# A change to a kernel

A Trainium2 kernel in Tile. Each change is traced through the code before it is run; then its result is given, and at the end why.

## The inputs

From the reference program:

~~~python
kernel_name = 'mk_decoder_postln_d4_seqx_r8_1b4884'
~~~

The reference program's inputs, by name, type and shape:

~~~text
x: float32 [128, 64, 128]
ctx_1024: float32 [128, 64, 128]
mask_BxS2_ik0: int32 [128, 64]
mask_Bx1xSxS2_bk0: bool [128, 1, 64, 64]
L0_attn_gate_w: float32 [128, 8]
L0_attn_gate_b: float32 [8]
L0_attn_w1: float32 [8, 128, 512]
L0_attn_b1: float32 [8, 512]
L0_attn_w2: float32 [8, 512, 128]
L0_attn_b2: float32 [8, 128]
L0_xattn_Wq: float32 [128, 128]
L0_xattn_bq: float32 [128]
L0_xattn_Wk: float32 [128, 128]
L0_xattn_bk: float32 [128]
L0_xattn_Wv: float32 [128, 128]
L0_xattn_bv: float32 [128]
L0_ffn_W1: float32 [512, 128]
L0_ffn_b1: float32 [512]
L0_ffn_W2: float32 [128, 512]
L0_ffn_b2: float32 [128]
L1_attn_Wq: float32 [128, 128]
L1_attn_Wk: float32 [128, 128]
L1_attn_Wv: float32 [128, 128]
L1_attn_Wo: float32 [128, 128]
L1_attn_lambda_q1: float32 [8]
L1_attn_lambda_k1: float32 [8]
L1_attn_lambda_q2: float32 [8]
L1_attn_lambda_k2: float32 [8]
L1_xattn_W_q: float32 [128, 128]
L1_xattn_W_k: float32 [128, 128]
L1_xattn_W_v: float32 [128, 128]
L1_xattn_b_v: float32 [128]
L1_xattn_W_o: float32 [128, 128]
L1_xattn_b_o: float32 [128]
L1_ffn_router_w: float32 [32, 128]
L1_ffn_router_b: float32 [32]
L1_ffn_weights1: float32 [32, 128, 32]
L1_ffn_bias1: float32 [32, 32]
L1_ffn_weights2: float32 [32, 32, 128]
L1_ffn_bias2: float32 [32, 128]
L2_attn_Wq: float32 [128, 128]
L2_attn_Wk: float32 [64, 128]
L2_attn_Wv: float32 [64, 128]
L2_attn_Wo: float32 [128, 128]
L2_attn_bo: float32 [128]
L2_xattn_q_w: float32 [128, 128]
L2_xattn_q_b: float32 [128]
L2_xattn_k_w: float32 [128, 128]
L2_xattn_k_b: float32 [128]
L2_xattn_v_w: float32 [128, 128]
L2_xattn_v_b: float32 [128]
L2_ffn_dw_kernel: float32 [128, 1, 3]
L2_ffn_dw_bias: float32 [128]
L2_ffn_pw_w: float32 [128, 128]
L2_ffn_pw_b: float32 [128]
L2_ffn_router_w: float32 [8, 128]
L2_ffn_router_b: float32 [8]
L2_ffn_expert_w: float32 [8, 128, 128]
L2_ffn_expert_b: float32 [8, 128]
L2_ffn_out_w: float32 [128, 128]
L2_ffn_out_b: float32 [128]
L2_ffn_norm_w: float32 [128]
L2_ffn_ff_down_w: float32 [32, 128]
L2_ffn_ff_down_b: float32 [32]
L2_ffn_ff_up_w: float32 [128, 32]
L2_ffn_ff_up_b: float32 [128]
L3_attn_W_qkva: float32 [384, 128]
L3_attn_gamma: float32 [128]
L3_xattn_Wq: float32 [128, 128]
L3_xattn_bq: float32 [128]
L3_xattn_Wk: float32 [128, 128]
L3_xattn_bk: float32 [128]
L3_xattn_Wv: float32 [128, 128]
L3_xattn_bv: float32 [128]
L3_xattn_Wo: float32 [128, 128]
L3_xattn_bo: float32 [128]
L3_ffn_wg: float32 [128, 8]
L3_ffn_W1: float32 [8, 128, 512]
L3_ffn_b1: float32 [8, 512]
L3_ffn_W2: float32 [8, 512, 128]
L3_ffn_b2: float32 [8, 128]
~~~

## The kernel

This version passes the check below. Parts that the changes do not touch are left out, as marked.

~~~python
import math
from contextlib import ExitStack
import numpy as np
import concourse.bass as bass
import concourse.tile as tile
from concourse import mybir
from concourse.masks import make_identity
from concourse._compat import with_exitstack
F32 = mybir.dt.float32
BF16 = mybir.dt.bfloat16
I32 = mybir.dt.int32
U8 = mybir.dt.uint8
AF = mybir.ActivationFunctionType
ALU = mybir.AluOpType
AX = mybir.AxisListType
PSUM = bass.MemoryType.PSUM
DRAM = bass.MemoryType.DRAM
P = 128
B, S, D = 128, 64, 128
NTOK = B * S
TPC = 4
CT = TPC * P
BPC = CT // S
NC = NTOK // CT
H, HD = 16, 8
FF, FK = 512, 4
E8, E32 = 8, 32
CAP = int(NTOK / E8 * 1.25) + 1
RT = 11
RP = -(-CAP // RT)
RCAP = RT * RP
LAMBDA_INIT = 0.8 - 0.6 * math.exp(-0.3 * 1)
LN_EPS = 1e-5
NEG = -1e30
SELBIG = float(2.0**100)
RSQRT_SEED = 1597463007.0
SPACES = {
    "wts": (8 * P, 3), "tab": (1024, 2), "h": (8 * 512, 2), "e": (2048, 2),
    "xT": (512, 2), "r": (512, 3), "qT": (512, 2), "kT": (BPC * (S + 2), 2), "o": (512, 2), "oT": (512, 2),
    "tmp": (512, 2), "t1": (256, 2), "ye": (512, 2),
}
LAYER_WEIGHTS = ["l0x", "l0f", "l1a", "l1x", "l1f", "l2a", "l2x", "l2f", "l3a", "l3x"]
def _rope_tables():
    f32 = np.float32
    inv = (1.0 / 10000.0 ** (np.arange(0, HD, 2, dtype=f32) / f32(HD))).astype(f32)
    pos = np.arange(S, dtype=f32)
    freqs = np.repeat(pos[:, None] * inv[None, :], 2, axis=-1)
    sv = ((np.arange(0, HD, 2, dtype=f32) + f32(0.4 * HD)) / f32(1.4 * HD)).astype(f32)
    power = (pos - S // 2) / f32(512.0)
    sc = (sv[None, :] ** power[:, None]).astype(f32)
    sc = np.concatenate([sc, sc], axis=-1)
    c, s = np.cos(freqs), np.sin(freqs)
    rows = [np.tile(t.T, (H, 1)) for t in (c * sc, s * sc, c * (1.0 / sc), s * (1.0 / sc))]
    return np.stack(rows, 1).astype(f32)
def _constants():
    f32 = np.float32
    p = np.arange(P)
    q, par = p % S, p // S
    k = np.arange(S)
    out = {}
    hmask = (p[:, None] // HD % 4 == np.arange(4)[None]).astype(f32)
    vm2 = (par[:, None] == np.arange(2)[None]).astype(f32)
    rev8 = np.broadcast_to(E8 - np.arange(E8), (P, E8)).astype(f32)
    rev32 = np.broadcast_to(E32 - np.arange(E32), (P, E32)).astype(f32)
    iota8 = np.broadcast_to(np.arange(E8), (P, E8)).astype(f32)
    out["small"] = np.concatenate([hmask, vm2, rev8, rev32, iota8], 1)
    g, r = p // 32, p % 32
    at = r[:, None] + 32 * np.arange(2)[None]
    idh = (at[:, :, None] == k).astype(f32)
    keep = (k < at[:, :, None]) | ((at[:, :, None] == 0) & (k == 0))
    causal = np.where(keep, 0.0, NEG).astype(f32)
    slopes = 2.0 ** -(4 * g[:, None] + np.arange(4)[None] + 1.0)
    dist = np.abs(at[:, :, None] - k)
    alibi = -dist[:, :, None, :] * slopes[:, None, :, None]
    neg = -(r[:, None] % 16 == np.arange(16)[None]).astype(f32)
    one = (r[:, None] == np.arange(32)[None]).astype(f32)
    out["half"] = np.concatenate([idh.reshape(P, -1), causal.reshape(P, -1), alibi.reshape(P, -1).astype(f32), neg, one], 1)
    out["rope"] = _rope_tables()
    rot = np.zeros((P, P), f32)
    rot[np.arange(1, P, 2), np.arange(0, P, 2)] = -1.0
    rot[np.arange(0, P, 2), np.arange(1, P, 2)] = 1.0
    tri = (p[:, None] < p[None]).astype(f32)
    out["sq"] = np.stack([rot, tri, np.ones((P, P), f32)], 1)
    sel = np.zeros((P, 8, P), f32)
    for j in range(8):
        for e in range(4):
            sel[4 * j + e, j, 32 * e : 32 * e + 32] = SELBIG
    out["sel"] = sel
    return out
_SMALL = {}
_o = 0
for _n, _w in (("hmask", 4), ("vm2", 2), ("rev8", 8), ("rev32", 32), ("iota8", 8)):
    _SMALL[_n] = (_o, _o + _w)
    _o += _w
def _square(w):
    return w.reshape(P, -1, P)
def _tall(w):
    return w.reshape(-1, P, P).transpose(1, 0, 2)
_WEIGHTS = {
    "l0x": lambda i: [_square(i[f"L0_xattn_W{n}"]) for n in "qkv"],
    "l0f": lambda i: [_square(i["L0_ffn_W1"].T), _tall(i["L0_ffn_W2"].T)],
    "l1a": lambda i: [_square(i[f"L1_attn_W{n}"].T) for n in "qkvo"] + [_square(i["L1_attn_Wq"]), _square(i["L1_attn_Wk"])],
    "l1x": lambda i: [_square(i[f"L1_xattn_W_{n}"]) for n in "qkvo"],
    "l1f": lambda i: [
        _square(i["L1_ffn_weights1"].transpose(1, 0, 2).reshape(P, E32 * 32)),
        _tall(i["L1_ffn_weights2"].reshape(E32 * 32, D)),
    ],
    "l2a": lambda i: [_square(i["L2_attn_Wq"].T)]
    + [_square(np.repeat(i[f"L2_attn_W{n}"].reshape(8, HD, D), 2, axis=0).reshape(P, D).T) for n in "kv"]
    + [_square(i["L2_attn_Wo"].T)],
    "l2x": lambda i: [_square(i[f"L2_xattn_{n}_w"].T) for n in "qkv"],
    "l2f": lambda i: [
        _square(i["L2_ffn_pw_w"].T),
        i["L2_ffn_expert_w"].transpose(2, 0, 1),
        _square(i["L2_ffn_out_w"].T),
        np.pad(i["L2_ffn_ff_up_w"].T, ((0, P - 32), (0, 0)))[:, None, :],
    ],
    "l3a": lambda i: [_square(i["L3_attn_W_qkva"].T)],
    "l3x": lambda i: [_square(i[f"L3_xattn_W{n}"]) for n in "qkvo"],
}
_NBLOCKS = {"l0x": 3, "l0f": 8, "l1a": 6, "l1x": 4, "l1f": 16, "l2a": 4, "l2x": 3, "l2f": 11, "l3a": 3, "l3x": 4}
_COLS = [
    ("l0b1", 32, lambda i: i["L0_attn_b1"].reshape(32, P).T),
    ("l3b1", 32, lambda i: i["L3_ffn_b1"].reshape(32, P).T),
    ("l0xbq", 1, lambda i: i["L0_xattn_bq"][:, None]),
    ("l0xbk", 1, lambda i: i["L0_xattn_bk"][:, None]),
    ("l0fb1", 4, lambda i: i["L0_ffn_b1"].reshape(4, P).T),
    ("l1xbv", 1, lambda i: i["L1_xattn_b_v"][:, None]),
    ("l1fb1", 8, lambda i: i["L1_ffn_bias1"].reshape(8, P).T),
    ("l2xbq", 1, lambda i: i["L2_xattn_q_b"][:, None]),
    ("l2xbk", 1, lambda i: i["L2_xattn_k_b"][:, None]),
    ("dw", 3, lambda i: i["L2_ffn_dw_kernel"].reshape(P, 3)),
# ... lines 133 to 146 left out
_ROWS = [
# ... lines 148 to 161 left out
_ROW_WIDTH = {"gateb": 8, "l1frb": 32, "l2frb": 8, "lam": 32}
def _spans(names_widths):
    at, o = {}, 0
    for n, w in names_widths:
        at[n] = (o, o + w)
        o += w
    return at, o
_COL_AT, _NCOL = _spans([(n, w) for n, w, _ in _COLS])
_ROW_AT, _NROW = _spans([(n, _ROW_WIDTH.get(n, P)) for n, _ in _ROWS])
def _laid_out(i):
    out = {
# ... lines 173 to 175 left out
        "amask": i["mask_Bx1xSxS2_bk0"].reshape(NTOK, S),
        "l0w1": i["L0_attn_w1"], "l0w2": i["L0_attn_w2"], "l0b2": i["L0_attn_b2"], "l1b2": i["L1_ffn_bias2"],
        "l3w1": i["L3_ffn_W1"], "l3w2": i["L3_ffn_W2"], "l3b2": i["L3_ffn_b2"].reshape(1, E8 * D),
        "cols": np.concatenate([f(i) for _, _, f in _COLS], 1),
# ... lines 180 to 186 left out
def tile_decoder(ctx: ExitStack, tc: tile.TileContext, a, out):
    nc = tc.nc
    const = ctx.enter_context(tc.tile_pool(name="const", bufs=1))
    slots = ctx.enter_context(tc.tile_pool(name="slots", bufs=1))
    space = ctx.enter_context(tc.tile_pool(name="space", bufs=2))
    sm = ctx.enter_context(tc.tile_pool(name="sm", bufs=2))
    psA = ctx.enter_context(tc.tile_pool(name="psA", bufs=5, space=PSUM))
    psB = ctx.enter_context(tc.tile_pool(name="psB", bufs=3, space=PSUM))
    dram = ctx.enter_context(tc.tile_pool(name="dram", bufs=1, space=DRAM))
    mm = nc.tensor.matmul
    V, A, G = nc.vector, nc.scalar, nc.gpsimd
    x_in = a["x"].rearrange("(c t p) d -> c p t d", t=TPC, p=P)
    c_in = a["ctx"].rearrange("(c t p) d -> c p t d", t=TPC, p=P)
    out_v = out.rearrange("(c t p) d -> c p t d", t=TPC, p=P)
    def resident(name, shape, src, eng=None):
        t = const.tile(shape, F32, tag=name, name=name)
        (eng or nc.sync).dma_start(out=t, in_=src)
        return t
    def work(tag, shape=(P, 512), name=None, dt=F32):
        width, bufs = SPACES[tag]
        t = space.tile([P, width], F32, tag=tag, name=name or tag, bufs=bufs)
        n = math.prod(shape[1:])
        t = t if dt == F32 else t.bitcast(dt)
        t = t[: shape[0], :n]
        if len(shape) > 2:
            ax = "abcd"[: len(shape) - 1]
            t = t.rearrange(f"p ({' '.join(ax)}) -> p {' '.join(ax)}", **dict(zip(ax[1:], shape[2:])))
        return t
    X = [const.tile([P, TPC, D], F32, tag=f"x{c}", name=f"x{c}") for c in range(NC)]
    nc.sync.dma_start(out=X[0], in_=x_in[0])
    cols = resident("cols", [P, _NCOL], a["cols"])
    rows = resident("rows", [P, _NROW], a["rows"].to_broadcast([P, _NROW]), nc.scalar)
    small = resident("small", [P, _o], a["c_small"], nc.scalar)
    def slot(n, shape, name):
        return slots.tile(list(shape), F32, tag=f"slot{n}", name=name)
    def load_experts(which, eng):
        t1, t2 = [], []
        for e in range(E8):
            t1.append(slot(2 * e, (P, FF), f"{which}_w1_{e}"))
            t2.append(slot(2 * e + 1, (P, FK, D), f"{which}_w2_{e}"))
            nc.sync.dma_start(out=t1[e], in_=a[f"{which}w1"][e])
            eng.dma_start(out=t2[e], in_=a[f"{which}w2"][e].rearrange("(k p) d -> p k d", p=P))
        return t1, t2
    experts0 = load_experts("l0", nc.scalar)
    for c in range(1, NC):
        nc.sync.dma_start(out=X[c], in_=x_in[c])
    sq = resident("sq", [P, 3, P], a["c_sq"], nc.scalar)
    rope = resident("rope", [P, 4, S], a["c_rope"], nc.scalar)
    W = {}
    def load_weights(n):
        if 0 < n < 11:
            name = LAYER_WEIGHTS[n - 1]
            parts = []
            for o in range(0, _NBLOCKS[name], 8):
                k = min(8, _NBLOCKS[name] - o)
                parts.append(work("wts", (P, k, P), f"w_{name}{o}"))
                nc.sync.dma_start(out=parts[-1], in_=a["w_" + name][:, o : o + k, :])
            W[n] = parts[0] if len(parts) == 1 else parts
    def table(name, shape, src):
        t = work("tab", shape, name)
        nc.sync.dma_start(out=t, in_=src)
        return t
    def col(n):
        return cols[:, _COL_AT[n][0] : _COL_AT[n][1]]
    def row(n):
        return rows[:, _ROW_AT[n][0] : _ROW_AT[n][1]]
    def sc(n):
        return small[:, _SMALL[n][0] : _SMALL[n][1]]
    ident = const.tile([P, P], F32, tag="ident", name="ident")
    make_identity(nc, ident)
    def bank(name):
        return psB.tile([P, 512], F32, tag="m", name=name)
    def wide(name):
        return psA.tile([P, 512], F32, tag="s", name=name)
    def transposed(src, name, bias=None, scale=None, pad=False):
        ps = bank(f"{name}_ps")
        for t in range(TPC):
            nc.tensor.transpose(ps[:, t * P : (t + 1) * P], src[:, t, :], ident)
        dst = work(name)
        if bias is not None:
            A.activation(dst, ps, AF.Identity, bias=bias)
        elif scale is not None:
            A.activation(dst, ps, AF.Identity, scale=scale)
        else:
            A.copy(dst, ps)
        return dst
    def rsqrt(v, n, name):
        y = sm.tile([P, n], F32, tag=f"rsy{n}", name=f"{name}_y")
        u = sm.tile([P, n], F32, tag=f"rsu{n}", name=f"{name}_u")
        b = sm.tile([P, n], I32, tag=f"rsb{n}", name=f"{name}_b")
        V.tensor_single_scalar(b, v.bitcast(I32), 1, ALU.logical_shift_right)
        V.tensor_scalar(y.bitcast(I32), b, -1.0, RSQRT_SEED, ALU.mult, ALU.add)
        for _ in range(3):
            V.tensor_tensor(u, y, y, ALU.mult)
            V.scalar_tensor_tensor(u, u, -0.5, v, ALU.mult, ALU.mult)
            V.scalar_tensor_tensor(y, u, 1.5, y, ALU.add, ALU.mult)
        return y
    def layernorm(c, r, store=False):
        st = sm.tile([P, TPC, 6], F32, tag="lnst", name="lnst")
        mv = sm.tile([P, TPC, 2], F32, tag="lnmv", name="lnmv")
        for t in range(TPC):
            V.bn_stats(st[:, t, :], r[:, t, :])
        for t in range(TPC):
            V.bn_aggr(mv[:, t, :], st[:, t, :])
        v = sm.tile([P, TPC], F32, tag="lnv", name="lnv")
        V.tensor_scalar(v, mv[:, :, 1], LN_EPS, None, ALU.add)
        y = rsqrt(v, TPC, "ln")
        for t in range(TPC):
            G.tensor_scalar(X[c][:, t, :], r[:, t, :], mv[:, t, 0:1], y[:, t : t + 1], ALU.subtract, ALU.mult)
        if store:
            nc.sync.dma_start(out=out_v[c], in_=X[c])
    def with_bias(c, name):
        xb = work("r", (P, TPC, D), "xb")
        G.tensor_tensor(xb, X[c], row(name)[:, None, :].to_broadcast([P, TPC, D]), ALU.add)
        return xb
    def add_norm(c, y, base=None):
        r = work("r", (P, TPC, D)) if base is None else base
        V.tensor_tensor(r, y.rearrange("p (t d) -> p t d", t=TPC), X[c] if base is None else base, ALU.add)
        layernorm(c, r)
    def pipelined(items, first, second):
        state = None
        for i in items:
            new = first(i)
            if state is not None:
                second(*state)
            state = (i, new)
        second(*state)
    def first_of(l, n, revn, shape, name, s=None, oh=None):
        m = sm.tile([*shape, 1], F32, tag=f"fo_m{shape[1]}_{n}", name=f"{name}_m")
        full = [*shape, n]
        V.tensor_reduce(m[:, :, 0], l, AX.X, ALU.max)
        if s is None:
            s = sm.tile(full, F32, tag=f"fo_s{shape[1]}_{n}", name=f"{name}_s")
            oh = sm.tile(full, F32, tag=f"fo_o{shape[1]}_{n}", name=f"{name}_o", bufs=4)
        V.tensor_tensor(s, l, m.to_broadcast(full), ALU.is_equal)
        V.tensor_tensor(s, s, sc(revn)[:, None, :].to_broadcast(full), ALU.mult)
        k = sm.tile([*shape, 1], F32, tag=f"fo_k{shape[1]}_{n}", name=f"{name}_k")
        V.tensor_reduce(k[:, :, 0], s, AX.X, ALU.max)
        V.tensor_tensor(oh, s, k.to_broadcast(full), ALU.is_equal)
        return oh, m
    def logits(srcT, w, n, bias, name, l=None):
        ps = bank(f"{name}_ps")
        for t in range(TPC):
            mm(ps[:, t * n : (t + 1) * n], srcT[:, t * P : (t + 1) * P], w, start=True, stop=True)
        if l is None:
            l = sm.tile([P, TPC, n], F32, tag=f"lg{n}", name=name)
        v = ps[:, : TPC * n].rearrange("p (t e) -> p t e", t=TPC)
        V.tensor_tensor(l, v, bias[:, None, :].to_broadcast([P, TPC, n]), ALU.add)
        return l
    def top2(l, name):
# ... lines 337 to 340 left out
        d = sm.tile([P, TPC, 1], F32, tag="t2d", name=f"{name}_d")
        V.tensor_tensor(d, m1, m2, ALU.subtract)
        p = sm.tile([P, 2, TPC, 1], F32, tag="t2p", name=f"{name}_p")
        A.activation(p[:, 0], d, AF.Sigmoid)
        A.activation(p[:, 1], d, AF.Sigmoid, scale=-1.0)
        w = sm.tile(full, F32, tag="t2w", name=f"{name}_w")
# ... lines 347 to 350 left out
    def moe_top2():
        t1, t2 = experts0
        b2 = work("tab", (32, TPC, D), "b2blk")
# ... lines 354 to 356 left out
        st = {}
        def begin(c):
            xT = transposed(X[c], "xT")
            ew = top2(logits(xT, col("gatew"), E8, row("gateb"), "lg"), "t2")
            ps = bank("ewT_ps")
            nc.tensor.transpose(ps[:32, :P], ew.rearrange("p t e -> p (t e)"), ident)
            ewT = work("t1", (32, P), "ewT")
            V.tensor_copy(ewT, ps[:32, :P])
            y0 = bank("y0")
            mm(y0, ewT, b2.rearrange("p t d -> p (t d)"), start=True, stop=True)
            acc = work("r", (P, TPC, D))
            V.tensor_tensor(acc, y0.rearrange("p (t d) -> p t d", t=TPC), X[c], ALU.add)
            st[c] = (xT, ew, acc)
        def hidden(ce):
            c, e = ce
            if e == 0:
                begin(c)
            xT = st[c][0]
            hT = work("h", (P, FK, 512), "hT")
            for k in range(0, FK, 2):
                ps = [wide("h_ps") for _ in range(2)]
                for j in range(2):
                    mm(ps[j], t1[e][:, (k + j) * P : (k + j + 1) * P], xT, start=True, stop=True)
                for j in range(2):
                    n = e * FK + k + j
                    A.activation(hT[:, k + j, :], ps[j], AF.Gelu_apprx_tanh, bias=col("l0b1")[:, n : n + 1])
            return hT
        def output(ce, hT):
            c, e = ce
            _, ew, acc = st[c]
            y = bank("y")
            for t in range(TPC):
                for k in range(FK):
                    mm(y[:, t * P : (t + 1) * P], hT[:, k, t * P : (t + 1) * P], t2[e][:, k, :], start=(k == 0), stop=(k == FK - 1))
            for t in range(TPC):
                V.scalar_tensor_tensor(acc[:, t, :], y[:, t * P : (t + 1) * P], ew[:, t, e : e + 1], acc[:, t, :], ALU.mult, ALU.add)
            if e == E8 - 1:
                layernorm(c, acc)
        pipelined([(c, e) for c in range(NC) for e in range(E8)], hidden, output)
    CTX = [None] * NC
    def load_context():
        for g in range(0, NC, 8):
            t = work("h", (P, 8 * TPC, D), "cin")
            for c in range(8):
                nc.sync.dma_start(out=t[:, c * TPC : (c + 1) * TPC, :], in_=c_in[g + c])
            for c in range(8):
                ps = bank("ctx_ps")
                for k in range(TPC):
                    nc.tensor.transpose(ps[:, k * P : (k + 1) * P], t[:, c * TPC + k, :], ident)
                CTX[g + c] = slot(g + c, (P, 512), f"ctx{g + c}")
                (A.copy if c % 2 else V.tensor_copy)(CTX[g + c], ps)
    def projected(w, srcT, name, bias=None):
        ps = bank(f"{name}_ps")
        mm(ps, w, srcT, start=True, stop=True)
        t = work(name)
        if bias is None:
            A.copy(t, ps)
        else:
            A.activation(t, ps, AF.Identity, bias=bias)
        return t
    def xattn_single():
        w = W[1]
        scale = 1.0 / math.sqrt(D)
        def scores(c):
# ... lines 421 to 424 left out
            s = psA.tile([P, TPC, S], F32, tag="s", name="s1_ps")
# ... lines 426 to 438 left out
            m = sm.tile([P, TPC, 1], F32, tag="m1", name="m1")
# ... lines 440 to 443 left out
            den = sm.tile([P, TPC], F32, tag="den1", name="den1")
            V.tensor_reduce(den, e, AX.X, ALU.add)
            V.reciprocal(den, den)
            return e, vz, den, xb
        def values(c, state):
            e, vz, den, xb = state
            ps = bank("p1_ps")
# ... lines 451 to 467 left out
    def ffn_ternary():
        w = W[2]
        wt = work("tab", (P, 2, FK, P), "tern")
        for n in range(2):
            src = w[:, 4 * n : 4 * n + 4, :].rearrange("p k m -> p (k m)")
            t = work("tmp", (P, 512), "absw")
            s = sm.tile([P, 1], F32, tag="terns", name="terns")
# ... lines 475 to 486 left out
            V.tensor_tensor(df, df, src, ALU.add)
        def hidden(c):
            xT = transposed(X[c], "xT")
            xb = with_bias(c, "l0fb2")
            hT = work("h", (P, FK, 512), "hT")
            for k in range(0, FK, 2):
                ps = [wide("h_ps") for _ in range(2)]
                for j in range(2):
                    mm(ps[j], wt[:, 0, k + j, :], xT, start=True, stop=True)
                for j in range(2):
                    A.activation(hT[:, k + j, :], ps[j], AF.Gelu, bias=col("l0fb1")[:, k + j : k + j + 1])
            return hT, xb
        def output(c, state):
            hT, xb = state
            y = bank("y")
            for t in range(TPC):
                for k in range(FK):
                    mm(y[:, t * P : (t + 1) * P], hT[:, k, t * P : (t + 1) * P], wt[:, 1, k, :], start=(k == 0), stop=(k == FK - 1))
            add_norm(c, y, xb)
        pipelined(range(NC), hidden, output)
    half = const.tile([P, 816], BF16, tag="half", name="half")
# ... lines 508 to 511 left out
    sel = const.tile([P, 16, S], BF16, tag="hsel", name="hsel")
    V.tensor_copy(sel, half[:, 768:784, None].to_broadcast([P, 16, S]))
    identh = const.tile([P, P], BF16, tag="identh", name="identh")
    V.tensor_copy(identh, ident)
    VX = [const.tile([P, BPC * 8 * 34], F32, tag=f"vx{n}", name=f"vx{n}") for n in range(2)]
    def rows32(t, g):
        return t[32 * g : 32 * g + 32]
    def mha(prepare, wv, finish, mask=None, diff=False):
# ... lines 520 to 522 left out
        st = {}
# ... lines 524 to 528 left out
        def expanded(x, n, eb):
            for h in range(4):
                mine = sc("hmask")[:, h : h + 1]
                dst = eb[:, n, h, :]
                if h < 2:
                    A.activation(dst, x, AF.Identity, scale=mine)
                else:
                    (G if h == 2 else V).tensor_scalar(dst, x, mine, None, ALU.mult)
        def load(c):
            st[c] = {}
            st[c]["steps"] = prepare(c, st[c])
        def project(c):
            s = st[c]
            s["eb"] = work("h", (P, 2, 4, 512), "eb")
            for n in range(2):
                x = s["steps"](n)
                s["qk"[n]] = x
                expanded(x, n, s["eb"])
# ... lines 547 to 565 left out
        def scores(c, hf):
            s = st[c]
            if hf == 0:
                s["m"] = sm.tile([P, 4, TPC, 4], F32, tag="m64", name="m64")
# ... lines 570 to 587 left out
        def maxima(c):
            s = st[c]
            m = s["m"].rearrange("p g t h -> p g (t h)")
            hl = sm.tile([P, 4, 2, 16], BF16, tag="hl", name="hl")
            V.tensor_copy(hl[:, :, 0, :], m)
            V.tensor_tensor(hl[:, :, 1, :], m, hl[:, :, 0, :], ALU.subtract)
            ps = bank("mT_ps").bitcast(BF16)[:, :P]
            nc.tensor.transpose(ps, hl.rearrange("p g n t -> p (g n t)"), identh)
            s["mT"] = sm.tile([P, P], BF16, tag="mT", name="mT")
            A.copy(s["mT"], ps)
# ... lines 598 to 625 left out
        def values(c, hf):
# ... lines 627 to 633 left out
            for u0 in range(0, 2, n_t):
# ... lines 635 to 643 left out
                rc = sm.tile([P, 8 * n_t, 2], F32, tag=f"rc{n_t}", name="rc")
# ... lines 645 to 647 left out
                if diff:
                    V.tensor_scalar(rc[:, :, 1], rc[:, :, 1], nlam, None, ALU.mult)
                    d = s["tmp"][:, u0]
                    V.tensor_tensor(d, src, rc[:, :, :, None].to_broadcast([P, 8, 2, dh]), ALU.mult)
                    G.tensor_tensor(o[:, t, :].rearrange("p (n d) -> p n d", n=8), d[:, :, 0, :], d[:, :, 1, :], ALU.add)
                else:
                    dst = o[:, t : t + 2, :].rearrange("p t (n i d) -> p (t n) i d", n=8, i=2)
                    V.tensor_tensor(dst, src, rc[:, :, :, None].to_broadcast([P, 16, 2, dh]), ALU.mult)
        nlam = lam_neg() if diff else None
        on = range(NC)
        for c in range(-2, NC + 1):
            last = finish(c - 1, st[c - 1]) if c - 1 in on else iter(())
            if c in on:
                weights(c, 0)
# ... lines 662 to 679 left out
            if c + 1 in on:
                maxima(c + 1)
            st.pop(c - 1, None)
    def out_projected(c, o, wo, bv=None, base=None):
        oT = transposed(o, "oT", bias=bv)
        yield
        y = bank("y")
        for t in range(TPC):
            mm(y[:, t * P : (t + 1) * P], oT[:, t * P : (t + 1) * P], wo, start=True, stop=True)
        add_norm(c, y, base() if base else None)
    def lam_neg():
        t = sm.tile([P, 2, HD], F32, tag="lamt", name="lamt")
        s = const.tile([P, 2], F32, tag="lams", name="lams")
        l = row("lam").rearrange("p (s n d) -> p s n d", s=2, n=2)
        V.tensor_tensor(t, l[:, 0], l[:, 1], ALU.mult)
        V.tensor_reduce(s, t, AX.X, ALU.add)
        A.activation(s, s, AF.Exp)
        n = const.tile([P, 1], F32, tag="nlam", name="nlam")
        V.tensor_tensor(n, s[:, 1:2], s[:, 0:1], ALU.subtract)
        V.tensor_scalar(n, n, -LAMBDA_INIT, None, ALU.add)
        return n
    def attn_diff():
        w = W[3]
        ps = bank("rot_ps")
        rot = work("tab", (P, 2, P), "wrot")
        for n in range(2):
            mm(ps[:, n * P : (n + 1) * P], w[:, 4 + n, :], sq[:, 0, :], start=True, stop=True)
        V.tensor_copy(rot, ps[:, : 2 * P].rearrange("p (n m) -> p n m", n=2))
        def rotated(xT, n):
            name = "qk"[n] + "T"
            full = [P, BPC, S]
            t = []
            for k, wk in enumerate((w[:, n, :], rot[:, n, :])):
                ps = bank(f"{name}_ps{k}")
                mm(ps, wk, xT, start=True, stop=True)
                d = work("tmp" if k else name, full, f"{name}{k}")
                V.tensor_tensor(d, ps.rearrange("p (b s) -> p b s", b=BPC), rope[:, 2 * n + k, None, :].to_broadcast(full), ALU.mult)
                t.append(d)
            G.tensor_tensor(t[0], t[0], t[1], ALU.add)
            return t[0].rearrange("p b s -> p (b s)")
        def prepare(c, s):
            xT = s["src"] = transposed(X[c], "xT")
            return lambda n: rotated(xT, n)
        def finish(c, s_):
            o = s_["o"]
            s = work("tmp", (P, TPC, D), "sq")
            V.tensor_tensor(s, o, o, ALU.mult)
            ms = sm.tile([P, TPC * 8], F32, tag="ms32", name="ms32")
            V.tensor_reduce(ms, s.rearrange("p t (h d) -> p (t h) d", h=8), AX.X, ALU.add)
            V.tensor_scalar(ms, ms, 1.0 / 16, 1e-5, ALU.mult, ALU.add)
            y = rsqrt(ms, TPC * 8, "rms")
            V.tensor_scalar(y, y, 1.0 - LAMBDA_INIT, None, ALU.mult)
            ov = o.rearrange("p t (h d) -> p (t h) d", h=8)
            V.tensor_tensor(ov, ov, y[:, :, None].to_broadcast([P, TPC * 8, 16]), ALU.mult)
            yield from out_projected(c, o, w[:, 3, :])
        mha(prepare, w[:, 2, :], finish, diff=True)
    def cross(w, bq, bk):
        def prepare(c, s):
            xT = transposed(X[c], "xT")
            s["src"] = CTX[c]
            return lambda n: (
                projected(w[:, 1, :], CTX[c], "kT", None if bk is None else col(bk)) if n
                else projected(w[:, 0, :], xT, "qT", None if bq is None else col(bq))
            )
        return prepare
    def everywhere(keys, other=False):
        def add(c, hf, s, t):
            for h in range(2):
                rows = idh[:, h, :]
                for x in range(2):
                    for g in range(4):
                        q = slice(x * S, (x + 1) * S)
                        if s:
                            k = rows32(keys, g)[:, h]
                            if not other:
                                mm(s[g][q], rows32(rows, g), k.to_broadcast([32, 8, S]), start=False, stop=(h == 1), skip_group_check=True)
                            else:
                                for u in range(2):
                                    mm(s[g][q, u * 256 : (u + 1) * 256], rows32(rows, g), k.rearrange("p h k -> p (h k)"), start=False, stop=(h == 1), skip_group_check=True)
                        elif not other:
                            mm(t[g][q], rows32(keys, g)[:, h, 0, :], rows32(rows, g)[:, None, :].to_broadcast([32, 8, S]), start=False, stop=False, skip_group_check=True)
                        else:
                            for u in range(2):
                                k = rows32(keys, g)[:, h, x::2, None, :].to_broadcast([32, 2, 2, S])
                                mm(t[g][q, u * 256 : (u + 1) * 256], rows32(rows, g), k, start=False, stop=False, skip_group_check=True)
        return add
    def xattn_causal():
        w = W[4]
        mha(
            cross(w, None, None), w[:, 2, :],
            lambda c, s: out_projected(c, s["o"], w[:, 3, :], bv=col("l1xbv"), base=lambda: with_bias(c, "l1xbo")),
            mask=everywhere(half[:, 128:256].rearrange("p (n h k) -> p n h k", n=2, h=1)),
        )
    def attn_alibi():
        w = W[6]
        def prepare(c, s):
            xT = s["src"] = transposed(X[c], "xT")
            return lambda n: projected(w[:, n, :], xT, "qk"[n] + "T")
        mha(
            prepare, w[:, 2, :],
            lambda c, s: out_projected(c, s["o"], w[:, 3, :], base=lambda: with_bias(c, "l2abo")),
            mask=everywhere(half[:, 256:768].rearrange("p (n h k) -> p n h k", n=2, h=4), other=True),
        )
    def xattn_padded():
        pi = work("tab", (P, 4, S), "padi", I32)
        for g in range(4):
            nc.sync.dma_start(out=pi[32 * g : 32 * g + 32], in_=a["kpad"].rearrange("(n r) k -> r n k", n=4))
        pad = sm.tile([P, 4, S], BF16, tag="padb", name="padb", bufs=1)
        V.tensor_scalar(pad, pi, 0.0, NEG, ALU.is_gt, ALU.mult)
        one = work("tab", (P, 32, S // 2), "oneb").bitcast(BF16).rearrange("p a b -> p (a b)").rearrange("p (r k) -> p r k", r=32)
        V.tensor_copy(one, half[:, 784:816, None].to_broadcast([P, 32, S]))
        def mask(c, hf, s, t):
            for u in range(2):
                for j in range(2):
                    b = BPC * c + 4 * hf + 2 * u + j
                    if s:
                        for g in range(4):
                            mm(
                                s[g][j * S : (j + 1) * S, u * 256 : (u + 1) * 256],
                                rows32(one, g)[:, b % 32, :], rows32(pad, g)[:, b // 32, None, :].to_broadcast([32, 4, S]),
                                start=False, stop=(u == 1), skip_group_check=True,
                            )
                        continue
                    for i in range(2):
                        for g in range(4):
                            mm(
                                t[g][i * S : (i + 1) * S].rearrange("p (u a j q) -> p u a j q", u=2, a=2, j=2)[:, u, :, j, :],
                                rows32(pad, g)[:, b // 32, :], rows32(one, g)[:, b % 32, None, :].to_broadcast([32, 2, S]),
                                start=False, stop=False, skip_group_check=True,
                            )
        def finish(c, s):
            r = with_bias(c, "l2xbv")
            G.tensor_tensor(r, s["o"], r, ALU.add)
            yield
            layernorm(c, r)
        mha(cross(W[7], "l2xbq", "l2xbk"), W[7][:, 2, :], finish, mask=mask)
    def xattn_masked():
        w = W[10]
        rows_of = a["amask"].rearrange("(c b n r) k -> c r b n k", b=BPC, n=2, r=32)
        store = {}
        begin = cross(w, "l3xbq", "l3xbk")
        def prepare(c, s):
            m = work("t1", (P, BPC, 2, S // 4), "mu").bitcast(U8).rearrange("p b n k -> p (b n k)").rearrange("p (b n k) -> p b n k", b=BPC, n=2)
            for g in range(4):
                nc.sync.dma_start(out=m[32 * g : 32 * g + 32], in_=rows_of[c])
            then = begin(c, s)
            def step(n):
                if n == 0:
                    f = work("ye", (P, BPC, 2, S // 2), "mf").bitcast(BF16).rearrange("p b n k -> p (b n k)")
                    f = store[c] = f.rearrange("p (b n k) -> p b n k", b=BPC, n=2)
                    V.tensor_scalar(f, m, 0.0, NEG, ALU.is_equal, ALU.mult)
                return then(n)
            return step
        def mask(c, hf, s, t):
            f = store[c]
            for h in range(2):
                for u in range(2):
                    for j in range(2):
                        b = 4 * hf + 2 * u + j
                        if s:
                            for g in range(4):
                                mm(
                                    s[g][j * S : (j + 1) * S, u * 256 : (u + 1) * 256],
                                    rows32(idh, g)[:, h, :], rows32(f, g)[:, b, h, None, :].to_broadcast([32, 4, S]),
                                    start=False, stop=(h == 1 and u == 1), skip_group_check=True,
                                )
                            continue
                        for i in range(2):
                            for g in range(4):
                                mm(
                                    t[g][i * S : (i + 1) * S].rearrange("p (u a j q) -> p u a j q", u=2, a=2, j=2)[:, u, :, j, :],
                                    rows32(f, g)[:, b, h, :], rows32(idh, g)[:, h, None, :].to_broadcast([32, 2, S]),
                                    start=False, stop=False, skip_group_check=True,
                                )
        mha(
            prepare, w[:, 2, :],
            lambda c, s: out_projected(c, s["o"], w[:, 3, :], bv=col("l3xbv"), base=lambda: with_bias(c, "l3xbo")),
            mask=mask,
        )
    def ffn_routed():
        w = W[5]
        sel = work("tab", (P, 8, P), "selh", BF16)
        self32 = work("e", (P, 8, P), "sel32")
        nc.sync.dma_start(out=self32, in_=a["c_sel"])
        V.tensor_copy(sel, self32)
        oh2 = work("tab", (P, 2, TPC, P), "oh2")
        b2 = const.tile([P, D], F32, tag="l1fb2", name="l1fb2")
        G.memset(b2, 0.0)
        nc.sync.dma_start(out=b2[:E32, :], in_=a["l1b2"])
        G.memset(oh2, 0.0)
        def hidden(c):
            xT = transposed(X[c], "xT")
            full = (P, TPC, E32)
            l = logits(xT, col("l1fr"), E32, row("l1frb"), "lg32", work("t1", full, "lg32"))
            oh, _ = first_of(l, E32, "rev32", [P, TPC], "rt", work("tmp", full, "rt_s"), work("o", full, "rt_o"))
            o = oh2[:, c % 2]
            V.tensor_copy(o[:, :, :E32], oh)
            ps = bank("oh_ps")
            for t in range(TPC):
                nc.tensor.transpose(ps[:, t * P : (t + 1) * P], o[:, t, :], ident)
            ohT = work("qT", name="ohT")
            A.copy(ohT, ps)
            ohm = work("kT", name="ohm", dt=BF16)
            G.tensor_scalar(ohm, ohT, -1.0, None, ALU.add)
            hT = work("h", (P, 8, 512), "hT8")
            for k in range(0, 8, 2):
                ps = [wide("h_ps") for _ in range(2)]
                for j in range(2):
                    mm(ps[j], w[0][:, k + j, :], xT, start=True, stop=False)
                    mm(ps[j], sel[:, k + j, :], ohm, start=False, stop=True)
                for j in range(2):
                    A.activation(hT[:, k + j, :], ps[j], AF.Relu, bias=col("l1fb1")[:, k + j : k + j + 1])
            return hT, ohT
        def output(c, state):
            hT, ohT = state
            y = bank("y")
            for t in range(TPC):
                q = slice(t * P, (t + 1) * P)
                for k in range(8):
                    mm(y[:, q], hT[:, k, q], w[1][:, k, :], start=(k == 0), stop=False)
                mm(y[:, q], ohT[:, q], b2, start=False, stop=True)
            r = work("r", (P, TPC, D))
            rf = r.rearrange("p t d -> p (t d)")
            V.scalar_tensor_tensor(rf, y, 0.0, X[c].rearrange("p t d -> p (t d)"), ALU.max, ALU.add)
            layernorm(c, r)
        pipelined(range(NC), hidden, output)
    def ffn_conv():
        w = W[8]
        st = {}
        def begin(c):
            ps = bank("xT_ps")
            for t in range(TPC):
                nc.tensor.transpose(ps[:, t * P : (t + 1) * P], X[c][:, t, :], ident)
            xp = work("kT", (P, BPC, S + 2), "xp")
            G.memset(xp[:, :, 0:2], 0.0)
            A.copy(xp[:, :, 2:], ps.rearrange("p (b s) -> p b s", b=BPC))
            xc = work("qT", (P, BPC, S), "xc")
            V.tensor_scalar(xc, xp[:, :, 0:S], col("dw")[:, 0:1], col("dwb"), ALU.mult, ALU.add)
            for k in (1, 2):
                V.scalar_tensor_tensor(xc, xp[:, :, k : k + S], col("dw")[:, k : k + 1], xc, ALU.mult, ALU.add)
            ps = bank("pw_ps")
            mm(ps, w[0][:, 0, :], xc.rearrange("p b s -> p (b s)"), start=True, stop=True)
            s = work("oT", name="pw")
            A.activation(s, ps, AF.Silu, bias=col("pwb"))
            x1T = work("xT", (P, BPC, S), "x1T")
            G.tensor_tensor(x1T, xp[:, :, 2:], s.rearrange("p (b s) -> p b s", b=BPC), ALU.add)
            x1T = x1T.rearrange("p b s -> p (b s)")
            ps = bank("pwT_ps")
            for t in range(TPC):
                nc.tensor.transpose(ps[:, t * P : (t + 1) * P], s[:, t * P : (t + 1) * P], ident)
            acc = work("o", (P, TPC, D), "acc")
            V.tensor_tensor(acc, ps.rearrange("p (t d) -> p t d", t=TPC), with_bias(c, "outb"), ALU.add)
            rw = top2(logits(x1T, col("l2fr"), E8, row("l2frb"), "lg"), "t2")
            st[c] = (x1T, acc, rw)
        def expert(ce):
            c, e = ce
            if e == 0:
                begin(c)
            ps = wide("ye_ps")
            mm(ps, w[(1 + e) // 8][:, (1 + e) % 8, :], st[c][0], start=True, stop=True)
            ye = work("ye")
            A.activation(ye, ps, AF.Silu, bias=col("l2fbe")[:, e : e + 1])
            return ye
        def combine(ce, ye):
            c, e = ce
            _, acc, rw = st[c]
            z = bank("z")
            for t in range(TPC):
                q = slice(t * P, (t + 1) * P)
                mm(z[:, q], ye[:, q], w[1][:, 1, :], start=True, stop=True)
            for t in range(TPC):
                V.scalar_tensor_tensor(acc[:, t, :], z[:, t * P : (t + 1) * P], rw[:, t, e : e + 1], acc[:, t, :], ALU.mult, ALU.add)
            if e == E8 - 1:
                end(c)
        def end(c):
            acc = st.pop(c)[1]
            s = work("tmp", (P, TPC, D), "sq")
            A.activation(s, acc, AF.Square)
            ms = sm.tile([P, TPC], F32, tag="ms4", name="ms4")
# ... lines 959 to 961 left out
            for t in range(TPC):
                V.scalar_tensor_tensor(acc[:, t, :], acc[:, t, :], y[:, t : t + 1], row("normw"), ALU.mult, ALU.mult)
            hT = transposed(acc, "oT")
            ps = bank("dn_ps")
            mm(ps[:32, :], col("downw"), hT, start=True, stop=True)
            g = work("tmp", (32, 512), "g32")
            A.activation(g, ps[:32, :], AF.Gelu, bias=col("downb")[:32])
            base = with_bias(c, "upb")
            G.tensor_tensor(base, base, acc, ALU.add)
# ... lines 971 to 974 left out
            add_norm(c, u, base)
        pipelined([(c, e) for c in range(NC) for e in range(E8)], expert, combine)
    def attn_scan():
        w = W[9]
        def first(c):
            s = work("tmp", (P, TPC, D), "sq")
            A.activation(s, X[c], AF.Square)
            ss = sm.tile([P, TPC], F32, tag="ms4", name="ms4")
# ... lines 983 to 987 left out
            for t in range(TPC):
                G.tensor_scalar(xn[:, t, :], X[c][:, t, :], y[:, t : t + 1], None, ALU.mult)
            xT = transposed(xn, "xT", scale=col("gamma"))
            q = bank("q_ps")
            mm(q, w[:, 0, :], xT, start=True, stop=True)
            ps = [wide("kva_ps") for _ in range(2)]
            for k in range(2):
                mm(ps[1 - k], w[:, 2 - k, :], xT, start=True, stop=True)
            g = work("qT", name="gate")
            A.activation(g, ps[1], AF.Sigmoid)
# ... lines 998 to 1002 left out
        def second(c, h):
            y = bank("y")
            for t in range(TPC):
                q = slice(t * P, (t + 1) * P)
                nc.tensor.transpose(y[:, q], h[:, q], ident)
            add_norm(c, y)
        pipelined(range(NC), first, second)
    NT = NTOK // P
    NROWS = E8 * RCAP
    buf = dram.tile([NROWS, D], F32, tag="buf", name="buf")
    yf = dram.tile([NROWS, D], F32, tag="yf", name="yf")
    zero = const.tile([P, 1, RP], F32, tag="zero", name="zero")
    G.memset(zero, 0.0)
    for e in range(E8):
        dst = buf[e * RCAP : (e + 1) * RCAP, :].rearrange("r d -> (r d)").rearrange("(p i f) -> p i f", p=P, i=RT)
        nc.sync.dma_start(out=dst, in_=zero.to_broadcast([P, RT, RP]))
    def ffn_switch():
        t1, t2 = load_experts("l3", nc.sync)
        b2 = table("l3b2", (P, E8 * D), a["l3b2"].to_broadcast([P, E8 * D]))
        LG = work("o", (P, NT, E8), "LG")
        for c in range(NC):
            xT = transposed(X[c], "xT")
            ps = bank("lg_ps")
            for t in range(TPC):
                mm(ps[:, t * E8 : (t + 1) * E8], xT[:, t * P : (t + 1) * P], col("wg"), start=True, stop=True)
            V.tensor_copy(LG[:, c * TPC : (c + 1) * TPC, :], ps[:, : TPC * E8].rearrange("p (t e) -> p t e", t=TPC))
        full = [P, NT, E8]
        def tmp(name, dt=F32):
            return sm.tile([P, NT], dt, tag=f"sw_{name}", name=f"sw_{name}", bufs=1)
        oh, m = first_of(LG, E8, "rev8", [P, NT], "sw", work("qT", full, "sw_s"), work("kT", full, "sw_oh"))
        ex = work("oT", full, "sw_ex")
        V.tensor_tensor(ex, LG, m.to_broadcast(full), ALU.subtract)
        A.activation(ex, ex, AF.Exp)
        cw = tmp("cw")
        V.tensor_reduce(cw, ex, AX.X, ALU.add)
        V.reciprocal(cw, cw)
        ohf = oh.rearrange("p t e -> p (t e)")
        inn, tot = bank("in_ps"), bank("tot_ps")
        mm(inn, sq[:, 1, :], ohf, start=True, stop=True)
        mm(tot, sq[:, 2, :], ohf, start=True, stop=True)
        ahead, one = work("r", full, "ahead"), tmp("one")
        ts = work("tmp", full, "sw_ts")
        G.memset(one, 1.0)
        V.tensor_copy(ts, tot.rearrange("p (t e) -> p t e", t=NT))
# ... lines 1047 to 1049 left out
        V.tensor_tensor(ahead, ahead, inn.rearrange("p (t e) -> p t e", t=NT), ALU.add)
        V.tensor_tensor(ahead, ahead, oh, ALU.mult)
        rank, slot, ok = tmp("rank"), tmp("slot"), tmp("ok")
        V.tensor_reduce(rank, ahead, AX.X, ALU.add)
        V.tensor_tensor(ex, oh, sc("iota8")[:, None, :].to_broadcast(full), ALU.mult)
        V.tensor_reduce(slot, ex, AX.X, ALU.add)
        V.scalar_tensor_tensor(slot, slot, float(RCAP), rank, ALU.mult, ALU.add)
# ... lines 1057 to 1059 left out
        V.tensor_tensor(slot, slot, ok, ALU.add)
        si, gi = tmp("si", I32), tmp("gi", I32)
        V.tensor_copy(si, slot)
        V.tensor_scalar(slot, slot, float(NROWS - 1), None, ALU.min)
        V.tensor_copy(gi, slot)
        for c in range(NC):
            for t in range(TPC):
                n = c * TPC + t
                G.indirect_dma_start(
                    out=buf[:, :], out_offset=bass.IndirectOffsetOnAxis(ap=si[:, n : n + 1], axis=0),
                    in_=X[c][:, t, :], in_offset=None, bounds_check=NROWS - 1, oob_is_err=False,
                )
        GROUPS = [(0, 4), (4, 4), (8, 3)]
        st = {}
        def begin(e):
            eb = work("e", (RP, RT, D), "eb")
            nc.sync.dma_start(out=eb, in_=buf[e * RCAP : (e + 1) * RCAP, :].rearrange("(p i) d -> p i d", p=RP))
            st[e] = eb
        def hidden(eg):
            e, g = eg
            if g == 0:
                begin(e)
            eb = st[e]
            i0, n = GROUPS[g]
            ps = bank("ebT_ps")
            for i in range(n):
                nc.tensor.transpose(ps[:, i * RP : (i + 1) * RP], eb[:, i0 + i, :], ident[:RP, :RP])
            ebT = work("xT")
            V.tensor_copy(ebT[:, : n * RP], ps[:, : n * RP])
            hT = work("h", (P, FK, 512), "hT")
            for k in range(0, FK, 2):
                ps = [wide("h_ps") for _ in range(2)]
                for j in range(2):
                    mm(ps[j][:, : n * RP], t1[e][:, (k + j) * P : (k + j + 1) * P], ebT[:, : n * RP], start=True, stop=True)
                for j in range(2):
                    b = e * FK + k + j
                    A.activation(hT[:, k + j, : n * RP], ps[j][:, : n * RP], AF.Gelu, bias=col("l3b1")[:, b : b + 1])
            return hT
        def output(eg, hT):
            e, g = eg
            i0, n = GROUPS[g]
            y = bank("y")
            for i in range(n):
                for k in range(FK):
                    mm(y[:RP, i * P : (i + 1) * P], hT[:, k, i * RP : (i + 1) * RP], t2[e][:, k, :], start=(k == 0), stop=(k == FK - 1))
            yo = work("r", (RP, n, D), "yo")
            bias = b2[:RP, None, e * D : (e + 1) * D].to_broadcast([RP, n, D])
            V.tensor_tensor(yo, y[:RP, : n * P].rearrange("p (i d) -> p i d", i=n), bias, ALU.add)
            rows_e = yf[e * RCAP : (e + 1) * RCAP, :].rearrange("(p i) d -> p i d", p=RP)
            nc.sync.dma_start(out=rows_e[:, i0 : i0 + n, :], in_=yo)
        pipelined([(e, g) for e in range(E8) for g in range(len(GROUPS))], hidden, output)
        for c in range(NC):
            r = work("r", (P, TPC, D))
            yg = work("ye", (P, TPC, D), "yg")
            for t in range(TPC):
                n = c * TPC + t
                G.indirect_dma_start(
                    out=yg[:, t, :], out_offset=None, in_=yf[:, :],
                    in_offset=bass.IndirectOffsetOnAxis(ap=gi[:, n : n + 1], axis=0), bounds_check=NROWS - 1, oob_is_err=False,
                )
                V.scalar_tensor_tensor(r[:, t, :], yg[:, t, :], cw[:, n : n + 1], X[c][:, t, :], ALU.mult, ALU.add)
# ... lines 1121 to 1130 left out
def kernel(**inputs):
# ... lines 1132 to 1135 left out
    aps = {
        n[3:-5]: nc.dram_tensor(n, v.shape, mybir.dt.from_np(v.dtype), kind="ExternalInput").ap() for n, v in arrays.items()
    }
    out = nc.dram_tensor("out_0_dram", (NTOK, D), F32, kind="ExternalOutput").ap()
# ... lines 1140 to 1144 left out
~~~

## The check

Each version is built for the chip and then run in the instruction-level simulator with its race detector on. The run must end, and the outputs must be finite and agree with the reference within bounds. A version can fail by a data race, a semaphore race, a deadlock, NaN or inf, wrong values, a read of memory that it has not written, or a refusal by the build. The simulator fills memory that was never written with NaN and refuses most reads of bytes that still belong to an earlier tile. Tile gives a tile its slot at its first write; tiles of one tag take their slots in the order in which the code first writes them, while other ready work may be reordered; a deadlock over slots is found when the kernel is built. The race detector takes semaphore waits and drains, with what follows from them, as order. Queue order serves between TensorE's matmuls and transposes, except in the row-tile case below; on another engine it does not order a compute instruction's write after an earlier compute instruction's read, whatever the distance. It also counts as data races, when nothing orders them, two engines on one PSUM bank and 32-partition quadrant, reads included; two matmuls from different row tiles of one tiling mode into one bank and quadrant; and two Pool instructions in which different Q7 cores both read or both write the same 16 partitions, the cores being counted from each operand's start partition. A wait on an engine's compute instruction covers its earlier compute instructions. Most reads of SBUF or PSUM bytes last written under another tensor's name are refused, padding included.

## Change 1, to the kernel above

~~~diff
--- before.py
+++ after.py
@@ -81,10 +81,11 @@
     rot[np.arange(0, P, 2), np.arange(1, P, 2)] = 1.0
     tri = (p[:, None] < p[None]).astype(f32)
     out["sq"] = np.stack([rot, tri, np.ones((P, P), f32)], 1)
-    sel = np.zeros((P, 8, P), f32)
-    for j in range(8):
-        for e in range(4):
-            sel[4 * j + e, j, 32 * e : 32 * e + 32] = SELBIG
+    sel = np.zeros((P, 2, P), f32)
+    for n in range(2):
+        for j in range(4):
+            for x in range(4):
+                sel[32 * j + 4 * (4 * n + j) + x, n, 32 * x : 32 * x + 32] = SELBIG
     out["sel"] = sel
     return out
 _SMALL = {}
@@ -858,51 +859,66 @@
         )
     def ffn_routed():
         w = W[5]
-        sel = work("tab", (P, 8, P), "selh", BF16)
-        self32 = work("e", (P, 8, P), "sel32")
+        sel = work("tab", (P, 2, P), "selh", BF16)
+        self32 = work("tmp", (P, 2, P), "sel32")
         nc.sync.dma_start(out=self32, in_=a["c_sel"])
         V.tensor_copy(sel, self32)
-        oh2 = work("tab", (P, 2, TPC, P), "oh2")
-        b2 = const.tile([P, D], F32, tag="l1fb2", name="l1fb2")
-        G.memset(b2, 0.0)
-        nc.sync.dma_start(out=b2[:E32, :], in_=a["l1b2"])
-        G.memset(oh2, 0.0)
-        def hidden(c):
+        b2 = work("tab", (P, D), "l1fb2")
+        for g in range(4):
+            nc.sync.dma_start(out=rows32(b2, g), in_=a["l1b2"])
+        st = {}
+        def choose(c):
             xT = transposed(X[c], "xT")
             full = (P, TPC, E32)
             l = logits(xT, col("l1fr"), E32, row("l1frb"), "lg32", work("t1", full, "lg32"))
             oh, _ = first_of(l, E32, "rev32", [P, TPC], "rt", work("tmp", full, "rt_s"), work("o", full, "rt_o"))
-            o = oh2[:, c % 2]
-            V.tensor_copy(o[:, :, :E32], oh)
+            o = work("oT", (P, TPC, 4, E32), "oh4")
+            V.tensor_copy(o, oh[:, :, None, :].to_broadcast([P, TPC, 4, E32]))
+            st[c] = xT, o
+        def spread(c):
+            xT, o = st[c]
             ps = bank("oh_ps")
             for t in range(TPC):
-                nc.tensor.transpose(ps[:, t * P : (t + 1) * P], o[:, t, :], ident)
+                nc.tensor.transpose(ps[:, t * P : (t + 1) * P], o[:, t].rearrange("p g e -> p (g e)"), ident)
             ohT = work("qT", name="ohT")
             A.copy(ohT, ps)
             ohm = work("kT", name="ohm", dt=BF16)
-            G.tensor_scalar(ohm, ohT, -1.0, None, ALU.add)
+            V.tensor_scalar(ohm, ps, -1.0, None, ALU.add)
+            st[c] = xT, ohT, ohm
+        def hidden(c):
+            xT, _, ohm = st[c]
             hT = work("h", (P, 8, 512), "hT8")
-            for k in range(0, 8, 2):
-                ps = [wide("h_ps") for _ in range(2)]
-                for j in range(2):
-                    mm(ps[j], w[0][:, k + j, :], xT, start=True, stop=False)
-                    mm(ps[j], sel[:, k + j, :], ohm, start=False, stop=True)
-                for j in range(2):
-                    A.activation(hT[:, k + j, :], ps[j], AF.Relu, bias=col("l1fb1")[:, k + j : k + j + 1])
-            return hT, ohT
-        def output(c, state):
-            hT, ohT = state
+            for n in range(2):
+                ps = [wide("h_ps") for _ in range(4)]
+                for j in range(4):
+                    mm(ps[j], w[0][:, 4 * n + j, :], xT, start=True, stop=False)
+                for j in range(4):
+                    mm(ps[j], rows32(sel, j)[:, n, :], rows32(ohm, j), start=False, stop=True)
+                for j in range(4):
+                    k = 4 * n + j
+                    A.activation(hT[:, k, :], ps[j], AF.Relu, bias=col("l1fb1")[:, k : k + 1])
+            return hT
+        def output(c, hT):
+            ohT = st.pop(c)[1]
             y = bank("y")
             for t in range(TPC):
                 q = slice(t * P, (t + 1) * P)
                 for k in range(8):
                     mm(y[:, q], hT[:, k, q], w[1][:, k, :], start=(k == 0), stop=False)
-                mm(y[:, q], ohT[:, q], b2, start=False, stop=True)
+                mm(y[:, q], rows32(ohT, t)[:, q], rows32(b2, t), start=False, stop=True)
             r = work("r", (P, TPC, D))
             rf = r.rearrange("p t d -> p (t d)")
             V.scalar_tensor_tensor(rf, y, 0.0, X[c].rearrange("p t d -> p (t d)"), ALU.max, ALU.add)
             layernorm(c, r)
-        pipelined(range(NC), hidden, output)
+        choose(0)
+        spread(0)
+        for c in range(NC):
+            if c + 1 < NC:
+                choose(c + 1)
+            hT = hidden(c)
+            if c + 1 < NC:
+                spread(c + 1)
+            output(c, hT)
     def ffn_conv():
         w = W[8]
         st = {}
~~~

### Trace

1. The hunks, in order.
- `_constants`: `sel` shrinks from (128, 8, 128) to (128, 2, 128), nonzero at row `32*j + 4*(4*n+j) + x`.
- Head of `ffn_routed`: `sel` in "tab", `self32` moves from "e" to "tmp"; `oh2` and both memsets go; `b2` moves from `const` to "tab", filled by four DMAs.
- `choose`: new tile `o` "oh4" in "oT", shape (128, 4, 4, 32).
- `spread`: transposes into a psB bank; `ohm` is now written by VectorE from `ps`, not by GpSimd from `ohT`.
- `hidden`: four psA tiles at once; mask matmuls on 32-row slices.
- `output`: the bias matmul takes `rows32(ohT, t)` and `rows32(b2, t)` into bank `y`.
- Driver: `pipelined` replaced by choose(c+1), hidden(c), spread(c+1), output(c).

2. Is the new `sel` right? Block k = 4n+j holds experts 4k..4k+3, 32 hidden units each. After the transposes, partition 32g+e of `ps` holds the one-hot of expert e for every g. `rows32(sel, j)[:, n, :]` is nonzero at local row 4k+x, columns 32x..32x+31. For n=0, j=0: rows 0..3. For n=0, j=2: 64+8..64+11. For n=1, j=3: 96+28..96+31 = 124..127, inside 128. Local row 4k+x of `rows32(ohm, j)` is oh−1 of expert 4k+x, so unit 32x+u gets 0 if chosen and −2^100 otherwise, and Relu gives 0. 2^100 is exact in bf16 and finite in fp32. The values equal the old mask. How `c_sel` reaches `a` is in left-out lines of `kernel`; the printed line takes `v.shape` from the array.

3. Who writes the new names before their first read? `self32`: 256 fp32 of "tmp" (width 512), by the DMA, before `V.tensor_copy(sel, self32)`. `sel`: 256 bf16, all written by that copy. `b2`: g=0..3 cover partitions 0..127, each with the 32×128 table. `o`: 4·4·32 = 512 columns, the full width of "oT", all written by the broadcast copy. The old memsets existed to zero columns 32..127 of `oh2` and rows 32..127 of `b2`; no unwritten part is read now. The waits that went with them guarded only those tiles.

4. Bias values. `rows32(ohT, t)[:, q]` is [32 experts, 128 tokens of tile t], `rows32(b2, t)` is [32, 128]; both start at partition 32t (0, 32, 64, 96), the output at PSUM partition 0 with 128 rows. The product is the chosen expert's bias row, as before.

5. Two engines on `ps` in `spread`. `A.copy(ohT, ps)` and `V.tensor_scalar(ohm, ps, -1.0, None, ALU.add)` both read bank "oh_ps" on all four quadrants. The Trainium skill, "PSUM — Partial Sum Buffer", states that a ScalarE read against a VectorE read of one bank and quadrant is a collision. Is it ordered? Both accesses are on one pool tile, and Tile's bank tracker serialises a same-bank pair of two engines within a tensor, so VectorE gets a wait on the ScalarE copy. The operand is legal: one PSUM input, fp32 read, bf16 written to SBUF, 512 bf16 in "kT" of width 528 fp32. This remains a second-rank risk.

6. Slots of the SBUF tags, run by hand.
- "tab" (2): `sel`, `b2`, both live through the layer, as `sel` and `oh2` were.
- "xT" (2): xT(c) lives until hidden(c). choose(0) takes slot 0, choose(1) slot 1, choose(2) needs xT(0), last read in hidden(0), already traced. At c=14 choose(15) needs xT(13), released in hidden(13).
- "oT" (2): o(c+1) is written in choose(c+1) and read in spread(c+1), one live.
- "qT" (2): ohT(c) lives until output(c); spread(c+1) takes the other slot; spread(c+2) comes after output(c).
- "kT" (2): ohm(c) is last read in hidden(c), before spread(c+1).
- "tmp" (2): `self32` is released by the copy, then rt_s(0), rt_s(1).
- "h" (2): one hT per trip.
No tag holds more live tiles than its count, and SBUF does not grow.

7. PSUM slots. psA has 5 banks and n=0 takes 4. For n=1 the first tile takes the fifth; the other three wait for the Relu of j=0,1,2 of n=0, which depend only on matmuls earlier in the TensorE stream. psB (3): xT_ps, lg32_ps, oh_ps, y are each read out by ScalarE or VectorE instructions that need nothing later. No cycle forms.

8. Mask matmuls in `hidden`. Row tiles j=0..3 write `ps[0..3]`, four live tiles, four banks, so the row tiles are apart from one another. In each bank the pair is a full 128-row matmul `start=True` and then one 32-row matmul `start=False, stop=True`. These are of different tiling modes, with one row tile per bank. `start=True` on `ps[j]` clears only that bank's bits, and the group in each bank is whole. When a bank is reused, the new write waits on the Relu, which waited on the earlier matmul.

9. Accumulation flags in `output`. t=0: k=0 clears the bank's bits and writes columns 0..127, k=1..7 add, the bias adds and stops. t=1: `start` clears the bits of the whole bank, data of columns 0..127 stays, and that group is already finished. Sums are right if writes land in order.

10. Are the four bias matmuls in `output` kept apart? All write the single tile `y = bank("y")`: t=0 from row tile 0 into columns 0..127, t=1 from row tile 32 into 128..255, t=2 from 64 into 256..383, t=3 from 96 into 384..511. Each has 128 output partitions, so all four quadrants of one bank. All four are in the same 32-row tiling mode, with different row tiles. The Trainium skill, "PSUM — Partial Sum Buffer", warns that different row tiles may not access one bank at once, that software must synchronise them, and that different addresses in one bank and quadrant still collide.

11. What orders bias matmul t=0 against t=1? Between them stand eight full matmuls `mm(y[:, q], hT[:, k, q], w[1][:, k, :], ...)`, on the same queue only. Tile gives two TensorE instructions queue order alone, and the check does not accept queue order across row tiles. A semaphore path would need some engine to wait on bias t=0 and TensorE to wait on that engine before bias t=1. The only reader of `y` is `V.scalar_tensor_tensor(rf, y, ...)` after t=3. The inputs `hT`, `ohT`, `b2`, `w[1]` are all written before t=0's bias matmul or independently of it, so their waits carry nothing about it. The mask code elsewhere sends row tile g to its own tile `s[g]` or `t[g]`; here no such split exists. One doubt: the detector might take order through the intervening full matmuls, bias t=0 before full matmul before bias t=1. The Trainium skill does not say.

12. Weighing. Values, initialisation, slots and operands close. The pair of readers on "oh_ps" comes earlier and would also be a data race, but Tile's bank tracking should order it. The unordered pair of row tiles 0 and 32 in bank `y` is present on every schedule and is first met in output(0). The forecast is a data race on PSUM bank `y`, with a pass possible only if order through the full matmuls is accepted.

Verdict before the run: it fails with a data race (chance of passing: 30 in 100).

### Result

The version failed with a data race.

~~~text
PsumBankConflict: PSUM bank conflict (core 0): PE WRITE(y_22122) and the earlier PE WRITE(y_22122) both use PSUM bank 5, partitions 0-31, and nothing orders them: the earlier instruction is PE instruction #15997 and engine PE is only synchronized with PE instructions through #15984. PSUM collision: two Tensor Engine matmuls from different row tiles (stationary operands at SBUF partitions 0 and 32, tiling mode 32x128) write the same PSUM bank quadrant (partitions 0-127 and 0-127) without ordering. The PE array runs different row tiles of one tiling mode concurrently; on trn2 this is NRT error 1004 (PSUM_COLLISION) at 4 or more fp32 columns per matmul and silently wrong sums at 1-2 columns.
Prior Instruction I-22131 :  PE Matmult wait:S[DMAHW0_49]>=160 out=[dt.float32@y_22122_set:[[512, 128], [1, 128]]] in=[dt.float32@l1fb2_22016_set:[[1024, 32], [1, 128]], dt.float32@ohT_22051_set:[[512, 32], [1, 128]]] start_tensor_calc=False stop_tensor_calc=True tile_size=(32, 128) tile_position=(0, 0) 
Current Instruction I-22140 :  PE Matmult wait:S[DMAHW1_49]>=160 out=[dt.float32@y_22122_set+128:[[512, 128], [1, 128]]] in=[dt.float32@l1fb2_22016_set+32768:[[1024, 32], [1, 128]], dt.float32@ohT_22051_set+16512:[[512, 32], [1, 128]]] start_tensor_calc=False stop_tensor_calc=True tile_size=(32, 128) tile_position=(32, 0) 
~~~

## Trying a fix

Steps 10 and 11 found it: I-22131 is the bias matmul of t=0 at position (0, 0), I-22140 that of t=1 at (32, 0), both in y_22122, bank 5. All four copies are equal, so group 0 can serve every t.

~~~diff
--- before.py
+++ after.py
@@ -906,5 +906,5 @@
                 for k in range(8):
                     mm(y[:, q], hT[:, k, q], w[1][:, k, :], start=(k == 0), stop=False)
-                mm(y[:, q], rows32(ohT, t)[:, q], rows32(b2, t), start=False, stop=True)
+                mm(y[:, q], rows32(ohT, 0)[:, q], rows32(b2, 0), start=False, stop=True)
             r = work("r", (P, TPC, D))
             rf = r.rearrange("p t d -> p (t d)")
~~~

All four bias matmuls now run at row tile 0, where queue order serves, and partitions 0 to 31 of `ohT` and `b2` hold the same one-hots and biases. Slots and bytes do not change. The mask matmuls keep one bank per row tile, and reuse of a bank passes through a Relu. The other three copies of `b2` go unread, so their DMAs get no wait from a reader, but one at the slot's release. That is a small risk, as are later faults not yet reached. Chance of passing: 87 in 100.

The patched version passed the check.

The run confirms that with all four bias matmuls on row tile 0 the order in bank `y` suffices and the values hold; the patched version was not run on a chip. The patch cures the fault without an added wait. It gives up the spread of the bias over four row tiles. The g=1 to 3 DMAs into `b2` now fill rows that nothing reads.

## Why change 1 failed

The rule is in the message and in the Trainium skill, "PSUM — Partial Sum Buffer": software must synchronise different row tiles that use one bank, and disjoint columns still collide. Before the change each bias matmul took all 128 rows of `ohT` and `b2`, so no two of them differed in row tile and queue order served. Message and page agree that such a collision harms a chip. Whether this pair overlaps across eight full matmuls was not run.

The trace in hindsight. The forecast was right, and steps 10 and 11 decided it by naming row tiles 0 and 32 in bank `y`. The doubt in step 11 is settled: the detector takes no order through the eight full matmuls between the two. The second risk, step 5's ScalarE and VectorE reads of "oh_ps", stands unchanged in the patched version, so the check accepts it, likely through Tile's bank tracking. Step 8's mask matmuls, kept apart by four `ps[j]` tiles, and the slot counts of steps 6 and 7 also stand there. Step 2 rested on left-out lines of `kernel` for how `c_sel` arrives and said so; the pass bears out the values.

To carry over. When a change slices matmul operands by 32-partition blocks, list the start partition, the tiling mode and the PSUM bank and output quadrants of each such matmul. Two from different row tiles of one tiling mode that write one bank and 32-partition quadrant need an order from a semaphore wait or a drain, and neither disjoint columns nor full matmuls queued between them supply it; the need goes away when both use one row tile or separate banks.
